# One-hot construction in the first edge pass: fused compare against an iota held in PSUM, and the PSUM layout it needs

A Trainium2 kernel in raw Bass, reviewed for correctness before it was run.

## The reference

~~~python
import numpy as np
import jax
import jax.numpy as jnp
def _softmax(x, axis=-1):
    return jax.nn.softmax(x, axis=axis)
def _gelu(x):
    return jax.nn.gelu(x, approximate=True)
def _silu(x):
    return jax.nn.silu(x)
def _sigmoid(x):
    return jax.nn.sigmoid(x)
def _layernorm(x, axis=-1, eps=1e-05):
    m = jnp.mean(x, axis=axis, keepdims=True)
    v = jnp.var(x, axis=axis, keepdims=True)
    return (x - m) / jnp.sqrt(v + eps)
def _scatter_add(tgt, idx, src, axis=0):
    return tgt.at[idx].add(src)
def _segment_sum(src, seg, n):
    return jax.ops.segment_sum(src, seg, n)
kernel_name = 'mk_gnn_preln_d2_gnn_r8_046941'
def setup_inputs(seed: int=0):
    np.random.seed(seed)
    _w = jnp.asarray
    def _rec_inputs():
        import jax
        import jax.numpy as jnp
        _gk = jax.random.key(seed)
        x = -0.0002117 + 1 * jax.random.normal(jax.random.fold_in(_gk, 1), (6250, 256), jnp.float32)
        src = jax.random.randint(jax.random.fold_in(_gk, 2), (100000,), 0, 6250, jnp.int32)
        dst = jax.random.randint(jax.random.fold_in(_gk, 3), (100000,), 0, 6250, jnp.int32)
        _o = jnp.argsort(dst, stable=True)
        src = src[_o]
        dst = dst[_o]
        edge_attr_64 = 0.000279952 + 1.00013 * jax.random.normal(jax.random.fold_in(_gk, 11), (100000, 64), jnp.float32)
        return (x, src, dst, edge_attr_64)
    x, src, dst, edge_attr_64 = _rec_inputs()
    def _L0_gnn_setup():
        import jax, jax.numpy as jnp
        import numpy as np
        N = 12500
        E = 40000
        CIN = 256
        EDIM = 64
        EEMB = 256
        H = 1024
        LN_EPS = 1e-05
        def _ln(x, g, b):
            m = jnp.mean(x, axis=-1, keepdims=True)
            v = jnp.var(x, axis=-1, keepdims=True)
            return (x - m) * jax.lax.rsqrt(v + LN_EPS) * g + b
        key = jax.random.key(seed)
        ks = jax.random.split(key, 16)
        def w(k, i, o):
            return (jax.random.normal(k, (i, o), jnp.float32) / np.sqrt(i)).astype(jnp.float32)
        return {'x': jax.random.normal(ks[0], (N, CIN), jnp.float32), 'edge_index': jax.random.randint(ks[1], (2, E), 0, N, dtype=jnp.int64), 'edge_attr': jax.random.normal(ks[2], (E, EDIM), jnp.float32), 'eps': jnp.float32(0.0), 'ee_w1': w(ks[3], EDIM, EEMB), 'ee_b1': jnp.zeros((EEMB,), jnp.float32), 'ee_w2': w(ks[4], EEMB, CIN), 'ee_b2': jnp.zeros((CIN,), jnp.float32), 'w1': w(ks[5], CIN, H), 'b1': jnp.zeros((H,), jnp.float32), 'g1': jnp.ones((H,), jnp.float32), 'be1': jnp.zeros((H,), jnp.float32), 'w2': w(ks[6], H, H), 'b2': jnp.zeros((H,), jnp.float32), 'g2': jnp.ones((H,), jnp.float32), 'be2': jnp.zeros((H,), jnp.float32), 'w3': w(ks[7], H, CIN), 'b3': jnp.zeros((CIN,), jnp.float32), 'bn_g': jnp.ones((CIN,), jnp.float32), 'bn_b': jnp.zeros((CIN,), jnp.float32)}
    _L0_gnn_all = _L0_gnn_setup()
    _L0_gnn_in = {k: v for k, v in _L0_gnn_all.items() if k in ('eps', 'ee_w1', 'ee_b1', 'ee_w2', 'ee_b2', 'w1', 'b1', 'g1', 'be1', 'w2', 'b2', 'g2', 'be2', 'w3', 'b3', 'bn_g', 'bn_b')}
    del _L0_gnn_all
    def _L1_gnn_setup():
        import jax, jax.numpy as jnp
        import numpy as np
        N = 6250
        E = 100000
        F_IN = 256
        K = 8
        F_OUT = 32
        NEG_SLOPE = 0.2
        key = jax.random.key(seed)
        k1, k2, k3, k4, k5, k6 = jax.random.split(key, 6)
        x = jax.random.normal(k1, (N, F_IN), dtype=jnp.float32)
        edge_index = jax.random.randint(k2, (2, E), 0, N, dtype=jnp.int64)
        W = jax.random.normal(k3, (F_IN, K * F_OUT), dtype=jnp.float32) * (2.0 / (F_IN + K * F_OUT)) ** 0.5
        b = jax.random.uniform(k4, (K * F_OUT,), dtype=jnp.float32)
        a_src = jax.random.normal(k5, (1, K, F_OUT), dtype=jnp.float32) * (2.0 / (K * F_OUT + 1)) ** 0.5
        a_trg = jax.random.normal(k6, (1, K, F_OUT), dtype=jnp.float32) * (2.0 / (K * F_OUT + 1)) ** 0.5
        return {'x': x, 'edge_index': edge_index, 'W': W, 'b': b, 'a_src': a_src, 'a_trg': a_trg}
    _L1_gnn_all = _L1_gnn_setup()
    _L1_gnn_in = {k: v for k, v in _L1_gnn_all.items() if k in ('W', 'b', 'a_src', 'a_trg')}
    del _L1_gnn_all
    return {'x': x, 'src': src, 'dst': dst, 'edge_attr_64': edge_attr_64, 'L0_gnn_eps': _L0_gnn_in['eps'], 'L0_gnn_ee_w1': _L0_gnn_in['ee_w1'], 'L0_gnn_ee_b1': _L0_gnn_in['ee_b1'], 'L0_gnn_ee_w2': _L0_gnn_in['ee_w2'], 'L0_gnn_ee_b2': _L0_gnn_in['ee_b2'], 'L0_gnn_w1': _L0_gnn_in['w1'], 'L0_gnn_b1': _L0_gnn_in['b1'], 'L0_gnn_g1': _L0_gnn_in['g1'], 'L0_gnn_be1': _L0_gnn_in['be1'], 'L0_gnn_w2': _L0_gnn_in['w2'], 'L0_gnn_b2': _L0_gnn_in['b2'], 'L0_gnn_g2': _L0_gnn_in['g2'], 'L0_gnn_be2': _L0_gnn_in['be2'], 'L0_gnn_w3': _L0_gnn_in['w3'], 'L0_gnn_b3': _L0_gnn_in['b3'], 'L0_gnn_bn_g': _L0_gnn_in['bn_g'], 'L0_gnn_bn_b': _L0_gnn_in['bn_b'], 'L1_gnn_W': _L1_gnn_in['W'], 'L1_gnn_b': _L1_gnn_in['b'], 'L1_gnn_a_src': _L1_gnn_in['a_src'], 'L1_gnn_a_trg': _L1_gnn_in['a_trg']}
def reference(x, src, dst, edge_attr_64, L0_gnn_eps, L0_gnn_ee_w1, L0_gnn_ee_b1, L0_gnn_ee_w2, L0_gnn_ee_b2, L0_gnn_w1, L0_gnn_b1, L0_gnn_g1, L0_gnn_be1, L0_gnn_w2, L0_gnn_b2, L0_gnn_g2, L0_gnn_be2, L0_gnn_w3, L0_gnn_b3, L0_gnn_bn_g, L0_gnn_bn_b, L1_gnn_W, L1_gnn_b, L1_gnn_a_src, L1_gnn_a_trg):
    import jax
    import jax.numpy as jnp
    def _L0_gnn_ref(x, edge_index, edge_attr, eps, ee_w1, ee_b1, ee_w2, ee_b2, w1, b1, g1, be1, w2, b2, g2, be2, w3, b3, bn_g, bn_b):
        import jax, jax.numpy as jnp
        import numpy as np
        N = 12500
        E = 40000
        CIN = 256
        EDIM = 64
        EEMB = 256
        H = 1024
        LN_EPS = 1e-05
        def _ln(x, g, b):
            m = jnp.mean(x, axis=-1, keepdims=True)
            v = jnp.var(x, axis=-1, keepdims=True)
            return (x - m) * jax.lax.rsqrt(v + LN_EPS) * g + b
        n = x.shape[0]
        sl = jnp.arange(n, dtype=edge_index.dtype)
        ei = jnp.concatenate([edge_index, jnp.stack([sl, sl], axis=0)], axis=1)
        ea = jnp.concatenate([edge_attr, jnp.zeros((n, edge_attr.shape[1]), edge_attr.dtype)], axis=0)
        src, dst = (ei[0], ei[1])
        e = jax.nn.relu(ea @ ee_w1 + ee_b1) @ ee_w2 + ee_b2
        msg = x[src] + e
        agg = jax.ops.segment_sum(msg, dst, num_segments=n)
        h = (1.0 + eps) * x + agg
        h = jax.nn.relu(_ln(h @ w1 + b1, g1, be1))
        h = jax.nn.relu(_ln(h @ w2 + b2, g2, be2))
        y = h @ w3 + b3
        out = x + y
        out = _ln(out, bn_g, bn_b)
        return jax.nn.relu(out)
    def _L1_gnn_ref(x, edge_index, W, b, a_src, a_trg):
        import jax, jax.numpy as jnp
        import numpy as np
        N = 6250
        E = 100000
        F_IN = 256
        K = 8
        F_OUT = 32
        NEG_SLOPE = 0.2
        n = x.shape[0]
        loops = jnp.arange(n, dtype=edge_index.dtype)
        src = jnp.concatenate([edge_index[0], loops])
        trg = jnp.concatenate([edge_index[1], loops])
        h_prime = (x @ W + b).reshape(n, K, F_OUT)
        h_src = jnp.sum(h_prime * a_src, axis=2)
        h_trg = jnp.sum(h_prime * a_trg, axis=2)
        e = h_src[src] + h_trg[trg]
        e = jax.nn.leaky_relu(e, negative_slope=NEG_SLOPE)
        e = e - jnp.max(e)
        exp_e = jnp.exp(e)
        denom = jax.ops.segment_sum(exp_e, trg, num_segments=n)
        alpha = exp_e / (denom[trg] + 1e-10)
        msg = h_prime[src] * alpha[:, :, None]
        out = jax.ops.segment_sum(msg, trg, num_segments=n)
        return out.reshape(n, K * F_OUT)
    edge_index = jnp.stack([src, dst])
    h = jnp.maximum(_layernorm(x, axis=-1), 0.0)
    x = x + _L0_gnn_ref(h, edge_index, edge_attr_64, L0_gnn_eps, L0_gnn_ee_w1, L0_gnn_ee_b1, L0_gnn_ee_w2, L0_gnn_ee_b2, L0_gnn_w1, L0_gnn_b1, L0_gnn_g1, L0_gnn_be1, L0_gnn_w2, L0_gnn_b2, L0_gnn_g2, L0_gnn_be2, L0_gnn_w3, L0_gnn_b3, L0_gnn_bn_g, L0_gnn_bn_b)
    h = jnp.maximum(_layernorm(x, axis=-1), 0.0)
    x = x + _L1_gnn_ref(h, edge_index, L1_gnn_W, L1_gnn_b, L1_gnn_a_src, L1_gnn_a_trg)
    return x
_drawn_inputs = setup_inputs
def setup_inputs(seed=0):
    import zlib
    import numpy as np
    out = dict(_drawn_inputs(seed))
    spreads = {'L0_gnn_ee_b1': (0.0, 0.322),
     'L0_gnn_ee_b2': (0.0, 0.1),
     'L0_gnn_b1': (0.0, 2.0),
     'L0_gnn_g1': (1.0, 0.2),
     'L0_gnn_be1': (0.0, 0.285),
     'L0_gnn_b2': (0.0, 0.1),
     'L0_gnn_g2': (1.0, 0.2),
     'L0_gnn_be2': (0.0, 0.27),
     'L0_gnn_b3': (0.0, 0.1),
     'L0_gnn_bn_g': (1.0, 0.2),
     'L0_gnn_bn_b': (0.0, 0.1)}
    factors = {'L1_gnn_a_trg': 23.262, 'L1_gnn_a_src': 3.138}
    for name, (base, spread) in spreads.items():
        noise = np.random.default_rng([zlib.crc32(name.encode()), seed]).standard_normal(out[name].shape)
        drawn = base * np.exp(spread * noise) if base else spread * noise
        out[name] = jnp.asarray(drawn.astype(out[name].dtype))
    for name, factor in factors.items():
        out[name] = (out[name] * factor).astype(out[name].dtype)
    return out
~~~

## The kernel before

This version passed the check below.

Parts that the change does not touch are left out, as marked.

~~~python
from contextlib import ExitStack
import concourse.bass as bass
from concourse import mybir
F32, F16, I32, I16 = mybir.dt.float32, mybir.dt.float16, mybir.dt.int32, mybir.dt.int16
BF16 = mybir.dt.bfloat16
ALU = mybir.AluOpType
ACT = mybir.ActivationFunctionType
AX = mybir.AxisListType.X
PE, DVE = mybir.EngineType.PE, mybir.EngineType.DVE
P = 128
N, D, E, ED, H = 6250, 256, 100000, 64, 1024
TN = 125
NT = N // TN
CB = 4
BE = CB * P
RING = 4
NB = -(-E // (BE * RING)) * RING
NBP = NB + RING
NCH = NBP * CB
KH, KD = H // P, D // P
HEADS, HD = 8, 32
TW = D + HEADS
AW = D + 2 * HEADS
LN_EPS = 1e-5
SLOPE = 0.2
GUARD = 1e-10
WS = 64.0
PG = 5
WROWS = KD + KH + KH * D // H
FAR = -1.0e30
CAP = 87.0
def build(nc, t, out):
    with ExitStack() as ctx:
        keep = Memory(nc, ctx)
        dram = {
            "tab0": nc.dram_tensor("tab0_scratch", (N, 2 * D), F16, kind="Internal").ap(),
            "tab1": nc.dram_tensor("tab1_scratch", (N, TW), F32, kind="Internal").ap(),
            "x1": nc.dram_tensor("x1_scratch", (N, D), F32, kind="Internal").ap(),
            "sched": nc.dram_tensor("sched_scratch", (2, NBP + 4), I32, kind="Internal").ap(),
            "spans": nc.dram_tensor("spans_scratch", (NBP + 4, 2), I32, kind="Internal").ap(),
        }
        sb = {"cols_in": keep.sem("cols_in")}
        for name, shape, dt in [
            ("acc", [P, NT, 2 * D], F32),
            ("ident", [P, P], F32), ("iota16", [P, TN], F16),
            ("negbase", [P, NT], F32), ("nodeid", [P, NT], F32),
            ("st", [P, NT, 2 * HEADS], F32),
            ("lneps", [P, 1], F32), ("rstd0", [P, NT], F32), ("nmr0", [P, NT], F32),
        ]:
            sb[name] = keep.sb(name, shape, dt)
        with ExitStack() as first:
# ... lines 52 to 56 left out
            with ExitStack() as edge_mlp:
                for name, shape, dt in [("ewa", [P, D], F16), ("ewb", [ED + 2, D], F16), ("dsts", [P, NCH + CB], F32)]:
                    sb[name] = Memory(nc, edge_mlp).sb(name, shape, dt)
                sb["srcs"] = sb["st"][:].rearrange("p t c -> p (t c)").bitcast(I32)
# ... lines 61 to 66 left out
class Memory:
    def __init__(self, nc, ctx):
        self.nc, self.ctx, self.sems = nc, ctx, []
    def sb(self, name, shape, dt):
        return self.ctx.enter_context(self.nc.sbuf_tensor(name, shape, dt))
    def ps(self, name, shape, dt=F32):
        return self.ctx.enter_context(self.nc.psum_tensor(name, shape, dt))
    def sem(self, name):
        self.sems.append(self.ctx.enter_context(self.nc.semaphore(name)))
        return self.sems[-1]
def prepare(nc, t, dram, sb):
    with ExitStack() as ctx:
        m = Memory(nc, ctx)
        acc, rstd, nmr = sb["acc"], sb["rstd0"], sb["nmr0"]
        CH = NT // PG
        HALF = 112
# ... lines 83 to 100 left out
        cmp_ = m.sb("cmp_", [half, 4, NT - 1], F32)
        tile = m.sb("tile", [half, 4], F32)
        sched_sb = m.sb("sched_sb", [half, 2, 2], I32)
        spans_sb = m.sb("spans_sb", [half, 2, 2], I32)
# ... lines 105 to 122 left out
        def _(sp):
# ... lines 124 to 132 left out
            for p in range(2):
                line = dram["sched"][p]
                sp.dma_start(line[1:NBP + 1].rearrange("(p j) -> p j", j=2), sched_sb[:, p, :]).then_inc(stored, 16)
                sp.dma_start(line[0:1].unsqueeze(0), sched_sb[0:1, p, 0:1]).then_inc(stored, 16)
            for c in range(CH):
                sp.wait_ge(tb_ready, c + 1)
# ... lines 139 to 144 left out
        def _(pool):
# ... lines 146 to 149 left out
            pool.iota(ithr[:], [[TN, NT - 1]], base=TN, channel_multiplier=0).then_inc(iotas, 1)
            pool.dma_start(sb["dsts"][:], t["dst_cols"]).then_inc(cols_in, 16)
            pool.memset(acc[:, 0:NT // 2, D:2 * D], 0.0)
            pool.wait_ge(ld_small, 16 * 6)
            for c in range(CH):
                pool.wait_ge(norm_ready, c + 1)
                if c >= 2:
                    pool.wait_ge(t_free, c - 1)
                pool.tensor_tensor(ht[:, c % 2], acc[0:TN, tiles(c), 0:D], b2bc[:].unsqueeze(1).broadcast_to([TN, PG, D]),
                                   ALU.add).then_inc(t_ready, 1)
            pool.wait_ge(cols_in, 16)
        @block.scalar
        def _(act):
# ... lines 163 to 182 left out
            act.wait_ge(consts, 1)
            act.activation(acc[:, NT // 2:NT, D:2 * D], sb["lneps"][:].unsqueeze(2).broadcast_to([P, NT - NT // 2, D]), ACT.Copy, scale=0.0)
            for c in range(CH + 2):
                if c >= 2:
# ... lines 187 to 195 left out
        def _(dve):
# ... lines 197 to 202 left out
            dve.wait_ge(iotas, 5)
            settled(dve.tensor_copy(sb["iota16"][:], icol[:, 0:TN]))
            settled(dve.tensor_copy(sb["negbase"][:], ineg[:]))
            settled(dve.tensor_copy(sb["nodeid"][:], inode[:]))
            settled(dve.tensor_copy(thr[:], ithr[:]))
            settled(dve.tensor_scalar(sb["ident"][:], idiag[:], 0.0, None, ALU.is_equal))
            def stats(c):
                dve.wait_ge(ld_x[c], 32)
# ... lines 211 to 213 left out
                for k in range(c * PG, (c + 1) * PG):
                    ins = dve.bn_aggr(mv[:, k, :], stat[:, k, :])
                ins.then_inc(var_ready, 1)
            def coefficients(c):
                dve.wait_ge(sd_ready, c + 1)
                settled(dve.reciprocal(rstd[0:TN, tiles(c)], rstd[0:TN, tiles(c)]))
                dve.scalar_tensor_tensor(out=nmr[0:TN, tiles(c)], in0=mv[:, tiles(c), 0], scalar=-1.0, in1=rstd[0:TN, tiles(c)],
                                         op0=ALU.mult, op1=ALU.mult).then_inc(coef_ready, 1)
            def own(c):
                h = acc[0:TN, tiles(c), 0:D]
                dve.wait_ge(t_ready, c + 1)
                settled(dve.scalar_tensor_tensor(out=h, in0=h, scalar=eps1[0:TN, :], in1=ht[:, c % 2], op0=ALU.mult, op1=ALU.add))
            def low(c):
                dve.wait_ge(hi_ready, c + 1)
                settled(dve.tensor_tensor(tb[:, c % 2, :, D:2 * D], ht[:, c % 2], tb[:, c % 2, :, 0:D], ALU.subtract))
                dve.sem_inc(tb_ready, 1)
                dve.sem_inc(t_free, 1)
            dve.wait_ge(ld_dst, 16)
            for j in range(2):
                settled(dve.tensor_reduce(ext[:, j:j + 1], drow[:, j, :], AX, ALU.min))
                settled(dve.tensor_reduce(ext[:, 2 + j:3 + j], drow[:, j, :], AX, ALU.max))
            dve.wait_ge(ld_small, 16 * 6)
            settled(dve.tensor_scalar(eps1[:], eps1[:], 1.0, None, ALU.add))
            settled(dve.tensor_copy(sb["ewa"][:], er[:]))
            settled(dve.tensor_copy(ebh[:], ebr[:]))
            settled(dve.tensor_tensor(sb["ewb"][:], ebr[:], ebh[:], ALU.subtract))
            dve.sem_inc(eb_split, 1)
            stats(0)
            coefficients(0)
            settled(dve.tensor_tensor(cmp_[:], ext[:].unsqueeze(2).broadcast_to([half, 4, NT - 1]),
                                      thr[0:half, :].unsqueeze(1).broadcast_to([half, 4, NT - 1]), ALU.is_ge))
            settled(dve.tensor_reduce(tile[:], cmp_[:], AX, ALU.add))
            settled(dve.tensor_copy(sched_sb[:, 0, :], tile[:, 0:2]))
            settled(dve.tensor_scalar(sched_sb[:, 1, :], tile[:, 2:4], 1.0, None, ALU.add))
            dve.tensor_copy(spans_sb[:], sched_sb[:].rearrange("p c j -> p j c")).then_inc(sched_ready, 1)
            for c in range(1, CH + 2):
                if c < CH:
                    stats(c)
                if c >= 2:
                    own(c - 2)
                if c < CH:
                    coefficients(c)
                if c >= 2:
                    low(c - 2)
    return range(m.sems[0].num, m.sems[-1].num + 1)
def one_hot16(dve, out, iota16, dsts, negbase, b, tile, passed=None):
    for k in range(CB):
        ins = dve.tensor_scalar(out[:, k, :], iota16[:], dsts[:, bass.ds(CB * (b + 1) + k, 1)],
                                negbase[:, bass.ds(tile, 1)], ALU.subtract, ALU.is_equal)
        if passed is not None and k == 0:
            ins.then_inc(passed, 1)
    return ins
def tiles_of(nc, engine, table, b, n):
    why = "the schedule counts the tile bounds that a dst has passed: 0 to NT - 1, and one more for ends"
    both = []
    for part, least in ((0, 0), (1, 1)):
        _, v = nc.values_load_multi_w_load_instructions(
            table[0:1, part, bass.ds(b + 1, n)], engines=[engine], min_val=least, max_val=NT - 1 + part,
            skip_runtime_bounds_check_because=why)
        both.append(v)
    return list(zip(*both))
def edges0(nc, t, dram, sb):
    with ExitStack() as ctx:
        m = Memory(nc, ctx)
        acc, iota16, negbase, ewa, ewb = sb["acc"], sb["iota16"], sb["negbase"], sb["ewa"], sb["ewb"]
        srcs = sb["srcs"]
        dsts = sb["dsts"]
        DEEP = 6
        FULL, REST = divmod(NB, DEEP)
        table = m.sb("table0", [1, 2, NBP + 4], I32)
        rows = m.sb("rows", [P, DEEP, CB, 2 * D], F16)
        ea = m.sb("ea", [P, 2, BE], F32)
        eab = m.sb("eab", [P, 2, BE], F16)
        eah = m.sb("eah", [ED + 2, 2, BE], F16)
        rh = m.sb("rh", [P, 2, CB, D], F16)
        rl = m.sb("rl", [P, 2, CB, D], F16)
        hot = m.sb("hot", [P, 3, CB, TN], F16)
        w = sb["w"]
        centred = m.sb("centred", [P, H], F32)
        wsum = m.sb("wsum", [P, 1], F32)
        wneg = m.sb("wneg", [P, 1], F32)
        wmean = m.sb("wmean", [P, WROWS], F32)
        TURNS = (NB // RING - 1) // WROWS
        assert 1 + WROWS * TURNS == NB // RING
        mlp_ps = m.ps("mlp_ps", [P, 2, CB, D])
        sum_ps = m.ps("sum_ps", [TN, 3, 2 * D])
        used_ps = m.ps("used_ps", [1, 1])
        ld_tab = m.sem("ld_tab")
        rows_ready = [m.sem(f"rows_ready{s}") for s in range(DEEP)]
        ea_ready = [m.sem(f"ea_ready{s}") for s in range(2)]
        ea_free = m.sem("ea_free")
        ones_ready = m.sem("ones_ready")
        ea_high = m.sem("ea_high")
        ea_split = m.sem("ea_split")
        mlp_done = m.sem("mlp_done")
        r_high = m.sem("r_high")
        r_split = m.sem("r_split")
        r_free = m.sem("r_free")
        rows_free = m.sem("rows_free")
        x_chain = m.sem("x_chain")
        hot_ready = m.sem("hot_ready")
        sum_done = m.sem("sum_done")
        sum_free = m.sem("sum_free")
        xhot_ready = m.sem("xhot_ready")
        xsum_done = m.sem("xsum_done")
        chain_sem = m.sem("e_chain")
        w_loaded, w_taken = m.sem("w_loaded"), m.sem("w_taken")
        wneg_ready, w_centred, w_high, w_split = m.sem("wneg_ready"), m.sem("w_centred"), m.sem("w_high"), m.sem("w_split")
        w_chain = m.sem("w_chain")
        def whole(r):
            return w[:, bass.ds(r, 1)].rearrange("p a q n -> p (a q n)").bitcast(F32)
        def half(r, q):
            return w[:, bass.ds(r, 1), q, :].rearrange("p a n -> p (a n)")
        lines = m.sem("e_lines")
        block = ctx.enter_context(nc.Block())
        @block.sync
        def _(sp):
            sp.dma_start(table[:, :, 0:NBP + 1], dram["sched"][:, 0:NBP + 1].unsqueeze(0)).then_inc(ld_tab, 16)
            def load(b, s):
                eb = t["edge_t"][bass.ds(b, 1)].rearrange("a d e -> (a d) e")
                sp.dma_start(ea[0:ED, s, :], eb).then_inc(ea_ready[s], 16)
                sp.dma_start(ea[ED:P, s, :], eb).then_inc(ea_ready[s], 16)
            def turn(i):
                for u in range(RING):
                    sp.wait_ge(ea_free, 1)
                    sp.sem_inc(ea_free, -1)
                    load(RING * i + u + 1, (u + 1) % 2)
            def load_row(r):
                sp.dma_start(whole(r), t["w_rows"][bass.ds(r, 1)].rearrange("a p n -> (a p) n")).then_inc(w_loaded, 16)
            load(0, 0)
            sp.sem_inc(ea_free, 1)
            load_row(0)
# ... lines 346 to 357 left out
        def _(pool):
            pool.memset(eah[ED:ED + 2, :, :], 1.0).then_inc(ones_ready, 1)
            for b in range(NB):
                if b >= DEEP:
                    pool.wait_ge(rows_free, b - DEEP + 1)
                for k in range(CB):
                    c = CB * b + k
                    pool.indirect_dma_start(
                        rows[:, b % DEEP, k, :], None, dram["tab0"],
                        bass.IndirectOffsetOnAxis(ap=srcs[:, c:c + 1], axis=0),
                    ).then_inc(rows_ready[b % DEEP], 16)
        @block.scalar
        def _(act):
# ... lines 371 to 384 left out
            def turn():
                for u in range(RING):
# ... lines 387 to 389 left out
                    act.sem_inc(mlp_done, -1)
                    act.wait_ge(r_free, 1)
                    act.sem_inc(r_free, -1)
                    act.activation(rh[:, s].rearrange("p k d -> p (k d)"), mlp_ps[:, s].rearrange("p k d -> p (k d)"),
                                   ACT.Relu).then_inc(r_high, 1)
            act.sem_inc(r_free, 2)
            act.sem_inc(w_split, 1)
            high_parts(0)
            turn()
            with act.Fori(0, WROWS) as r:
                with act.Fori(0, TURNS):
                    turn()
                row(r)
        @block.tensor
        def _(pe):
            def edge_mlp(s):
                pe.wait_ge(ea_split, 1)
                pe.sem_inc(ea_split, -1)
                pe.sem_inc(ea_free, 1)
                for k in range(CB):
                    e = slice(k * P, (k + 1) * P)
                    pe.matmul(mlp_ps[:, s, k, :], eab[:, s, e], ewa[:], start=True, stop=False)
                    ins = pe.matmul(mlp_ps[:, s, k, :], eah[:, s, e], ewb[:], start=False, stop=True)
                ins.then_inc(mlp_done, 1)
            def sums(out, h, ring, s):
                for k in range(CB):
                    lhs = hot[:, h, k, :]
                    pe.matmul(out[:, 0:D], lhs, rows[:, ring, k, 0:D], start=(k == 0), stop=False, skip_group_check=True)
                    pe.matmul(out[:, 0:D], lhs, rows[:, ring, k, D:2 * D], start=False, stop=False, skip_group_check=True)
                    pe.matmul(out[:, D:2 * D], lhs, rh[:, s, k, :], start=False, stop=False, skip_group_check=True)
                    ins = pe.matmul(out[:, D:2 * D], lhs, rl[:, s, k, :], start=False, stop=(k == CB - 1), skip_group_check=True)
                return ins
            pe.wait_ge(ld_tab, 16)
            pe.wait_ge(ones_ready, 1)
            pe.sem_inc(ones_ready, -1)
            pe.sem_inc(sum_free, 2)
            edge_mlp(0)
            def body(tiles, i, u):
                s = u % 2
                edge_mlp(1 - s)
                lo, end = tiles[u]
                pe.wait_ge(hot_ready, 1)
                pe.sem_inc(hot_ready, -1)
                pe.wait_ge(sum_free, 1)
                pe.sem_inc(sum_free, -1)
                pe.wait_ge(r_split, 1)
                pe.sem_inc(r_split, -1)
                pe.wait_ge(rows_ready[u], 16 * CB * (i + 1))
                sums(sum_ps[:, s, :], s, u, s).then_inc(sum_done, 1)
                with pe.If(end > lo + 1):
                    with pe.Fori(lo + 1, end):
                        pe.wait_ge(xhot_ready, 1)
                        pe.sem_inc(xhot_ready, -1)
                        sums(sum_ps[:, 2, :], 2, u, s).then_inc(xsum_done, 1)
                pe.matmul(used_ps[:], ewa[:, 0:1], ewa[:, 0:1], start=True, stop=True).then_inc(r_free, 1)
                pe.matmul(used_ps[:], ewa[:, 0:1], ewa[:, 0:1], start=True, stop=True).then_inc(rows_free, 1)
            with pe.Fori(0, FULL) as i:
                tiles = tiles_of(nc, PE, table, DEEP * i, DEEP)
                for u in range(DEEP):
                    body(tiles, i, u)
            tiles = tiles_of(nc, PE, table, DEEP * FULL, REST)
            for u in range(REST):
                body(tiles, FULL, u)
        @block.vector
        def _(dve):
            def low_parts(s):
                dve.wait_ge(ea_high, 2)
                dve.sem_inc(ea_high, -2)
                dve.tensor_tensor(eab[ED:P, s, :], ea[ED:P, s, :], eab[ED:P, s, :], ALU.subtract).then_inc(ea_split, 1)
            def add(s, lo):
                dve.wait_ge(chain_sem, 1)
                dve.sem_inc(chain_sem, -1)
                dve.wait_ge(sum_done, 1)
                dve.sem_inc(sum_done, -1)
                a = acc[0:TN, bass.ds(lo, 1), :].rearrange("p a c -> p (a c)")
                dve.tensor_tensor(a, a, sum_ps[:, s, :], ALU.add).then_inc(sum_free, 1)
            def extra_hot(b, x):
                one_hot16(dve, hot[:, 2], iota16, dsts, negbase, b, x).then_inc(xhot_ready, 1)
            def add_extra(x):
                dve.wait_ge(xsum_done, 1)
                dve.sem_inc(xsum_done, -1)
                ax = acc[0:TN, bass.ds(x, 1), :].rearrange("p a c -> p (a c)")
                dve.tensor_tensor(ax, ax, sum_ps[:, 2, :], ALU.add).then_inc(x_chain, 1)
                dve.wait_ge(x_chain, 1)
                dve.sem_inc(x_chain, -1)
            def main_hot(b, s, lo):
                one_hot16(dve, hot[:, s], iota16, dsts, negbase, b, lo, chain_sem).then_inc(hot_ready, 1)
            def low_activations(s):
                dve.wait_ge(r_high, 1)
                dve.sem_inc(r_high, -1)
                dve.scalar_tensor_tensor(out=rl[:, s].rearrange("p k d -> p (k d)"), in0=mlp_ps[:, s].rearrange("p k d -> p (k d)"),
                                         scalar=0.0, in1=rh[:, s].rearrange("p k d -> p (k d)"),
                                         op0=ALU.max, op1=ALU.subtract).then_inc(r_split, 1)
            def advance(b, s, lo, end, following):
                with dve.If(end > lo + 1):
                    extra_hot(b - 1, end - 1)
                    add(1 - s, lo)
                    low_parts(1 - s)
                    low_activations(s)
                    main_hot(b + 1, 1 - s, following)
                    add_extra(end - 1)
                    with dve.If(end > lo + 2):
                        with dve.Fori(lo + 1, end - 1) as x:
                            extra_hot(b - 1, x)
                            add_extra(x)
                with dve.Else():
                    low_parts(1 - s)
                    low_activations(s)
                    add(1 - s, lo)
                    main_hot(b + 1, 1 - s, following)
            dve.memset(wmean[:, 0:KD + KH], -WS / H)
            dve.memset(wmean[:, KD + KH:WROWS], 0.0).then_inc(w_chain, 1)
            dve.wait_ge(w_chain, 1)
            dve.sem_inc(w_chain, -1)
            dve.wait_ge(ld_tab, 16)
            main_hot(0, 0, tiles_of(nc, DVE, table, 0, 1)[0][0])
            dve.wait_ge(chain_sem, 1)
            dve.sem_inc(chain_sem, -1)
            low_parts(0)
            def turn(i):
                tiles = tiles_of(nc, DVE, table, RING * i - 1, RING + 2)
                for u in range(RING):
                    b, s = RING * i + u, u % 2
                    if u or not isinstance(i, int):
                        advance(b, s, *tiles[u], tiles[u + 2][0])
                    else:
                        low_parts(1 - s)
                        low_activations(s)
                        main_hot(b + 1, 1 - s, tiles[u + 2][0])
            def row_mean(r):
                dve.wait_ge(w_loaded, 16)
                dve.sem_inc(w_loaded, -16)
                dve.tensor_reduce(wsum[:], whole(r), AX, ALU.add).then_inc(w_chain, 1)
                dve.wait_ge(w_chain, 1)
                dve.sem_inc(w_chain, -1)
                dve.sem_inc(w_taken, 1)
                dve.tensor_tensor(wneg[:], wsum[:], wmean[:, bass.ds(r, 1)], ALU.mult).then_inc(wneg_ready, 1)
            def row_low(r):
                dve.wait_ge(w_high, 1)
                dve.sem_inc(w_high, -1)
                dve.tensor_tensor(half(r, 1), centred[:], half(r, 0), ALU.subtract).then_inc(w_split, 1)
            turn(0)
            for _ in range(4):
                dve.sem_inc(lines, 1)
            with dve.Fori(0, WROWS) as r:
                row_mean(r)
                with dve.Fori(0, TURNS) as k:
                    turn(TURNS * r + k + 1)
                row_low(r)
            lo, end = tiles_of(nc, DVE, table, NB - 1, 1)[0]
            add((NB - 1) % 2, lo)
            with dve.If(end > lo + 1):
                with dve.Fori(lo + 1, end) as x:
                    extra_hot(NB - 1, x)
                    add_extra(x)
            dve.wait_ge(w_split, 1)
def nodes(nc, t, dram, sb, stale):
    with ExitStack() as ctx:
# ... lines 548 to 586 left out
        rrow = m.sb("rrow", [TN, 2], F32)
        z_ps = [m.ps(f"z{j}_ps", [P, 2, 512]) for j in (1, 2)]
        tv_ps = m.ps("tv_ps", [P, 3, TN])
        hv_ps = m.ps("hv_ps", [P, 3, TN])
        y_ps = m.ps("y_ps", [P, D])
        gp_ps = m.ps("gp_ps", [P, 512])
        t_ps, h_ps, v_ps = tv_ps[:, 0:KD, :], hv_ps[:, 0:KD, :], [hv_ps[:, KD, :], tv_ps[:, KD, :]]
        g_ps = gp_ps[:, 0:KD * TN].rearrange("p (k n) -> p k n", n=TN)
# ... lines 595 to 630 left out
        def one(ap, i):
            return ap[bass.ds(i, 1)].rearrange("a p c -> (a p) c")
        def bodies(eng, body):
            first, last = 4, NT - 2
# ... lines 635 to 667 left out
        def _(pool):
            def turnable(i, p):
                pool.tensor_copy(ur[:, p, :], acc[0:TN, bass.ds(i, 1), :].rearrange("p a c -> p (a c)")).then_inc(ur_ready, 1)
            turnable(0, 0)
            turnable(1, 1)
# ... lines 673 to 684 left out
            def body(i, p):
# ... lines 686 to 690 left out
                if has(i, 0):
                    pool.tensor_copy(acc[0:TN, bass.ds(i, 1), 0:TW].rearrange("p a c -> p (a c)"), zero[0:TN, :].broadcast_to([TN, TW]))
                if has(i, 0):
                    folded(0)
# ... lines 695 to 710 left out
        def _(pe):
            def turn(i, p):
# ... lines 713 to 716 left out
                ins.then_inc(t_done, 1)
            def products(out, hi, lo, whi, wlo, n, ks=None, rows=False):
                for k in ks or range(n):
                    for q, (x_, w_) in enumerate(((hi, whi), (lo, whi), (hi, wlo))):
# ... lines 721 to 735 left out
            def output(ks):
                return products(y_ps[0:TN, 0:D], lambda k: ah[1][:, 0, k, :], lambda k: al[1][:, 0, k, :],
                                lambda k: w3(k, 0), lambda k: w3(k, 1), KH, ks, rows=True)
            def variance(j):
                pe.wait_ge(ssq_ready[j], 1)
                pe.sem_inc(ssq_ready[j], -1)
                pe.matmul(v_ps[j], ones[:], ssq[j][:], start=True, stop=True).then_inc(var_done[j], 1)
            pe.sem_inc(y_free, 1)
            pe.sem_inc(p_free, 1)
            def make_h(i, p):
                pe.wait_ge(v1_read, 1)
                pe.sem_inc(v1_read, -1)
                for j in range(KD):
                    f = slice(j * P, (j + 1) * P)
                    pe.matmul(h_ps[:, j, :], w2e[:, 0, f], rt[:, 0, :], start=True, stop=False)
                    own = pe.matmul(h_ps[:, j, :], ur[:, p, f], ident[0:TN, 0:TN], start=False, stop=False)
                    if j == KD - 1:
# ... lines 753 to 755 left out
            def bias_sums():
                pe.wait_ge(ld_cols, 16)
                pe.wait_ge(ones_ready, 1)
                pe.matmul(y_ps[:, 0:KH], ones[:], cols["b1"][:], start=True, stop=True)
                pe.matmul(y_ps[:, KH:2 * KH], ones[:], cols["b2"][:], start=True, stop=True).then_inc(csum_done, 1)
            def scores():
                pe.wait_ge(ld_att, 32)
# ... lines 763 to 829 left out
        def _(act):
# ... lines 831 to 855 left out
            def squares():
# ... lines 857 to 860 left out
                act.activation(a[0][:], z[0][:], ACT.Square).then_inc(sq_ready[0], 1)
            def activated(j, g, be, between=None):
                act.wait_ge(zn_ready[j], 1)
                act.sem_inc(zn_ready[j], -1)
# ... lines 865 to 880 left out
            def body(i, p):
# ... lines 882 to 905 left out
                if has(i, 2):
                    act.wait_ge(hx_ready[p], 16)
                    act.sem_inc(hx_ready[p], -16)
                    act.activation(hx[:, p, 0, :], hx[:, p, 1, :], ACT.Relu, bias=sb["nmr0"][0:TN, bass.ds(i - 2, 1)],
                                   scale=sb["rstd0"][0:TN, bass.ds(i - 2, 1)]).then_inc(h0_ready, 1)
                if has(i, 1):
                    biased(1, "b2", 1)
# ... lines 913 to 917 left out
        def _(dve):
# ... lines 919 to 955 left out
            def squares():
                dve.wait_ge(z2_ready, 1)
                dve.sem_inc(z2_ready, -1)
                dve.tensor_tensor(a[1][:], z[1][:], z[1][:], ALU.mult).then_inc(sq_ready[1], 1)
            def scaled(j, read=None):
                dve.wait_ge(sd_ready[j], 1)
                dve.sem_inc(sd_ready[j], -1)
# ... lines 963 to 966 left out
                dve.sem_inc(chain_sem, -1)
                dve.tensor_tensor(z[j][:], z[j][:], rstd[j][:].unsqueeze(1).broadcast_to([P, KH, TN]), ALU.mult).then_inc(zn_ready[j], 1)
            def low(j, slot):
                dve.wait_ge(ah_ready[j], 1)
                dve.sem_inc(ah_ready[j], -1)
                dve.tensor_tensor(al[j][:, slot], a[j][:], ah[j][:, slot], ALU.subtract).then_inc(chain_sem, 1)
                dve.wait_ge(chain_sem, 1)
                dve.sem_inc(chain_sem, -1)
# ... lines 975 to 992 left out
            def low_h():
                dve.wait_ge(hh_ready, 1)
                dve.sem_inc(hh_ready, -1)
                dve.scalar_tensor_tensor(out=hl[:], in0=h_ps, scalar=1.0 / WS, in1=hh[:],
                                         op0=ALU.mult, op1=ALU.subtract).then_inc(h_split, 1)
            low_h()
            score_parts()
            def body(i, p):
# ... lines 1001 to 1055 left out
                if has(i, 4):
                    dve.tensor_copy(sb["st"][0:TN, bass.ds(i - 4, 1), :].rearrange("p a c -> p (a c)"), prow[:, D:AW]).then_inc(st_kept, 1)
                if isinstance(i, int) and i == 0:
                    scores_kept()
            bodies(dve, body)
def split3(dve, chain_sem, x, parts, rest):
    dve.tensor_copy(parts[0], x).then_inc(chain_sem, 1)
    dve.wait_ge(chain_sem, 1)
    dve.sem_inc(chain_sem, -1)
    dve.tensor_tensor(rest, x, parts[0], ALU.subtract).then_inc(chain_sem, 1)
    dve.wait_ge(chain_sem, 1)
    dve.sem_inc(chain_sem, -1)
    dve.tensor_copy(parts[1], rest).then_inc(chain_sem, 1)
    dve.wait_ge(chain_sem, 1)
    dve.sem_inc(chain_sem, -1)
    dve.tensor_tensor(parts[2], rest, parts[1], ALU.subtract).then_inc(chain_sem, 1)
    dve.wait_ge(chain_sem, 1)
    dve.sem_inc(chain_sem, -1)
# ... lines 1074 to 1082 left out
def edges1(nc, t, dram, sb, keep):
# ... lines 1084 to 1087 left out
    with ExitStack() as ctx:
# ... lines 1089 to 1091 left out
        KT = TN + 1
        TC = 2 * HEADS
        PAIR = RING // 2
        DEEP = 2 * RING
# ... lines 1096 to 1146 left out
        LAST = NB // RING - 1
# ... lines 1148 to 1167 left out
        def _(sp):
            sp.dma_start(srcs[:], t["src_cols"]).then_inc(ld_idx, 16)
            dst_rows = t["dst_flat"].rearrange("(b r e) -> b (r e)", r=PAIR, e=BE)
            def load(pair, h):
                sp.dma_start(dstb[:, h * PAIR:(h + 1) * PAIR, :].rearrange("p r e -> p (r e)"),
                             dst_rows[bass.ds(pair, 1)].broadcast_to([P, PAIR * BE])).then_inc(dstb_ready[h], 16)
            load(0, 0)
            sp.dma_start(table[:, 0:NBP + 1, :], dram["spans"][0:NBP + 1, :].unsqueeze(0)).then_inc(ld_tab, 16)
            load(1, 1)
            x1_v, fits = dram["x1"].rearrange("(t p) c -> p t c", p=TN), 2 * D - TW
            tab_v = dram["tab1"].rearrange("(t p) c -> p t c", p=TN)
            def load_x1(tiles):
                sp.dma_start(acc[0:TN, tiles, TW:2 * D], x1_v[:, tiles, 0:fits]).then_inc(ld_x1, 16)
                sp.dma_start(x1_tail[:, tiles, :], x1_v[:, tiles, fits:D]).then_inc(ld_x1, 16)
            def load_self(tile):
                sp.dma_start(hs[:], tab_v[:, bass.ds(tile, 1), 0:D].rearrange("p a c -> p (a c)")).then_inc(hs_ready, 16)
            load_self(NT - 1)
            load_x1(slice(LAST + 1, NT))
# ... lines 1186 to 1199 left out
        def _(pool):
            pool.dma_start(dsts[:], t["dst_cols"]).then_inc(ld_dst, 16)
            pool.wait_ge(ld_idx, 16)
            for b in range(NB):
                if b >= DEEP:
                    pool.wait_ge(rows_free, b - DEEP + 1)
                for k in range(CB):
                    c = CB * b + k
# ... lines 1208 to 1212 left out
        def _(act):
            act.activation(tiny[:], sb["lneps"][0:1, :], ACT.Exp)
            def exponents(s, row):
                act.activation(feat[:, row, :, D:TW], d[:, s], ACT.Exp)
                act.activation(p_ps[:], d[:, s], ACT.Exp).then_inc(p_ready, 1)
            def scaled(tile, heads):
                for h in heads:
                    f = slice(h * HD, (h + 1) * HD)
# ... lines 1221 to 1247 left out
        def _(pe):
            def targets(out, h, tile, first):
                for k in range(CB):
                    lhs = hot_t[0:KT, h, k * P:(k + 1) * P]
# ... lines 1252 to 1265 left out
            def other_sums(row, lo, end):
                with pe.If(end > lo + 1):
                    with pe.Fori(lo + 1, end):
                        pe.wait_ge(xhot_ready, 1)
                        pe.sem_inc(xhot_ready, -1)
                        sums(sum_ps[2], RING, row).then_inc(xsum_done, 1)
            def prepared(s, row, lo, end):
                targets(ht_ps[s], row, lo, True)
                other_targets(ht_ps[s], lo, end)
                pe.matmul(used_ps[:], ident[:, 0:1], ident[:, 0:1], start=True, stop=True).then_inc(ht_done, 1)
            pe.wait_ge(smax_in, 1)
            pe.sem_inc(smax_in, -1)
            pe.transpose(sum_ps[0][0:HEADS, 0:TN], part[:], ident[0:TN, 0:TN]).then_inc(smax_turned, 1)
            pe.wait_ge(diag_ready, 1)
            pe.sem_inc(diag_ready, -1)
            pe.matmul(sum_ps[1][:, 0:HEADS], ones[:, 0:TN], diag[:], start=True, stop=True).then_inc(smax_done, 1)
            pe.wait_ge(ld_tab, 16)
            pe.wait_ge(trg_ready, 1)
# ... lines 1284 to 1316 left out
        def _(dve):
# ... lines 1318 to 1321 left out
            def slot_of(slot):
                return rows[:, bass.ds(slot, 1)].rearrange("p a k c -> p (a k) c")
            def node_hot(slot, row, tile):
                return dve.tensor_scalar(hot_t[0:KT, slot, :], dstb[0:KT, row, :], nid[0:KT, bass.ds(tile, 1)], None, ALU.is_equal)
            def first_hot(row, lo):
# ... lines 1327 to 1340 left out
            def weighted(u, slot):
                p = p_ps[:].unsqueeze(3).broadcast_to([P, CB, HEADS, HD])
                return dve.tensor_tensor(feat[:, u, :, 0:D].rearrange("p k (h f) -> p k h f", h=HEADS),
                                         slot_of(slot)[:, :, 0:D].rearrange("p k (h f) -> p k h f", h=HEADS), p, ALU.mult)
            def add(slot, tile):
                a = acc[0:TN, bass.ds(tile, 1), 0:TW].rearrange("p a c -> p (a c)")
                return dve.tensor_tensor(a, a, sum_ps[slot][:], ALU.add)
            def add_self(tile):
                dve.wait_ge(hs_scaled, 1)
                dve.sem_inc(hs_scaled, -1)
                a = acc[0:TN, bass.ds(tile, 1), 0:D].rearrange("p a c -> p (a c)")
                dve.tensor_tensor(a, a, hs[:], ALU.add).then_inc(hs_free, 1)
            def edge_hot(slot, b, tile):
                at = dsts[:, bass.ds(CB * (b + 1), CB)].unsqueeze(2).broadcast_to([P, CB, TN])
                return dve.scalar_tensor_tensor(out=hot[:, slot], in0=at, scalar=negbase[:, bass.ds(tile, 1)],
                                                in1=iota_ps[:].unsqueeze(1).broadcast_to([P, CB, TN]),
                                                op0=ALU.add, op1=ALU.is_equal)
            def extra_hot(b, x):
                edge_hot(RING, b, x).then_inc(xhot_ready, 1)
            def add_extra(x):
                dve.wait_ge(xsum_done, 1)
# ... lines 1362 to 1411 left out
            def body_of(spans, half):
                def body(i, u):
# ... lines 1414 to 1416 left out
                    def usual():
# ... lines 1418 to 1435 left out
                        if has(i, u, 1):
                            await_(dve, e_ready, i, u, 1, 2)
                            shifted(following, 1 - s).then_inc(d_ready, 1)
                            edge_hot(following, b + 1, spans[u + 2][0]).then_inc(rows_free, 1)
                        if u == RING - 2:
                            dve.tensor_tensor(maxima[:], maxima[:], e[:], ALU.max).then_inc(max_read, 1)
# ... lines 1442 to 1494 left out
def finish(nc, t, dram, sb, maxima, selfmax, ctrg, x1_tail, out):
    with ExitStack() as ctx:
# ... lines 1497 to 1504 left out
        FB = 5
# ... lines 1506 to 1509 left out
        ON_ACT = (3, 6, 9)
# ... lines 1511 to 1515 left out
        HALF = 112
# ... lines 1517 to 1539 left out
        def _(pe):
# ... lines 1541 to 1544 left out
            pe.sem_inc(mrow_ready, -1)
            pe.matmul(top_ps[:], ones[:], mrow[:], start=True, stop=True).then_inc(top_done, 1)
        @block.vector
        def _(dve):
# ... lines 1549 to 1581 left out
_PLAIN = ["x", "L0_gnn_eps", "L0_gnn_ee_w1", "L0_gnn_ee_b1", "L0_gnn_ee_w2", "L0_gnn_ee_b2", "L1_gnn_W"]
_COLS = ["L0_gnn_b1", "L0_gnn_g1", "L0_gnn_be1", "L0_gnn_b2", "L0_gnn_g2", "L0_gnn_be2",
         "L1_gnn_a_src", "L1_gnn_a_trg", "L1_gnn_b", "L0_gnn_ee_b1"]
_ROWS = ["L0_gnn_b3", "L0_gnn_bn_g", "L0_gnn_bn_b", "L1_gnn_b"]
def kernel(**inputs):
# ... lines 1587 to 1606 left out
    t = {n: nc.dram_tensor(n, v.shape, mybir.dt.from_np(v.dtype), kind="ExternalInput").ap() for n, v in a.items()}
    out = nc.dram_tensor("out", (N, D), F32, kind="ExternalOutput").ap()
# ... lines 1609 to 1612 left out
~~~

## The change

The first edge pass builds its fp16 one-hot matrices with four `tensor_scalar` instructions per block, one per 128 edges. The new `one_hot16` handles two groups at a time with `scalar_tensor_tensor`, computing `dst + negbase == iota`, the same form the second edge pass uses. That halves the Vector instructions per block. The iota row is copied once into PSUM as fp32. It shares the eighth PSUM bank, `last_ps`, with the one-element target of the marker matmuls.

~~~diff
--- before.py
+++ after.py
@@ -255,12 +255,13 @@
                     coefficients(c)
                 if c >= 2:
                     low(c - 2)
     return range(m.sems[0].num, m.sems[-1].num + 1)
-def one_hot16(dve, out, iota16, dsts, negbase, b, tile, passed=None):
-    for k in range(CB):
-        ins = dve.tensor_scalar(out[:, k, :], iota16[:], dsts[:, bass.ds(CB * (b + 1) + k, 1)],
-                                negbase[:, bass.ds(tile, 1)], ALU.subtract, ALU.is_equal)
+def one_hot16(dve, out, iota_ps, dsts, negbase, b, tile, passed=None):
+    for k in range(0, CB, 2):
+        at = dsts[:, bass.ds(CB * (b + 1) + k, 2)].unsqueeze(2).broadcast_to([P, 2, TN])
+        ins = dve.scalar_tensor_tensor(out=out[:, k:k + 2, :], in0=at, scalar=negbase[:, bass.ds(tile, 1)],
+                                       in1=iota_ps.unsqueeze(1).broadcast_to([P, 2, TN]), op0=ALU.add, op1=ALU.is_equal)
         if passed is not None and k == 0:
             ins.then_inc(passed, 1)
     return ins
 def tiles_of(nc, engine, table, b, n):
@@ -296,9 +297,10 @@
         TURNS = (NB // RING - 1) // WROWS
         assert 1 + WROWS * TURNS == NB // RING
         mlp_ps = m.ps("mlp_ps", [P, 2, CB, D])
         sum_ps = m.ps("sum_ps", [TN, 3, 2 * D])
-        used_ps = m.ps("used_ps", [1, 1])
+        last_ps = m.ps("last_ps", [P, 512])
+        used_ps, iota_ps = last_ps[0:1, 0:1], last_ps[:, 128:128 + TN]
         ld_tab = m.sem("ld_tab")
         rows_ready = [m.sem(f"rows_ready{s}") for s in range(DEEP)]
         ea_ready = [m.sem(f"ea_ready{s}") for s in range(2)]
         ea_free = m.sem("ea_free")
@@ -440,10 +442,10 @@
                     with pe.Fori(lo + 1, end):
                         pe.wait_ge(xhot_ready, 1)
                         pe.sem_inc(xhot_ready, -1)
                         sums(sum_ps[:, 2, :], 2, u, s).then_inc(xsum_done, 1)
-                pe.matmul(used_ps[:], ewa[:, 0:1], ewa[:, 0:1], start=True, stop=True).then_inc(r_free, 1)
-                pe.matmul(used_ps[:], ewa[:, 0:1], ewa[:, 0:1], start=True, stop=True).then_inc(rows_free, 1)
+                pe.matmul(used_ps, ewa[:, 0:1], ewa[:, 0:1], start=True, stop=True).then_inc(r_free, 1)
+                pe.matmul(used_ps, ewa[:, 0:1], ewa[:, 0:1], start=True, stop=True).then_inc(rows_free, 1)
             with pe.Fori(0, FULL) as i:
                 tiles = tiles_of(nc, PE, table, DEEP * i, DEEP)
                 for u in range(DEEP):
                     body(tiles, i, u)
@@ -463,18 +465,18 @@
                 dve.sem_inc(sum_done, -1)
                 a = acc[0:TN, bass.ds(lo, 1), :].rearrange("p a c -> p (a c)")
                 dve.tensor_tensor(a, a, sum_ps[:, s, :], ALU.add).then_inc(sum_free, 1)
             def extra_hot(b, x):
-                one_hot16(dve, hot[:, 2], iota16, dsts, negbase, b, x).then_inc(xhot_ready, 1)
+                one_hot16(dve, hot[:, 2], iota_ps, dsts, negbase, b, x).then_inc(xhot_ready, 1)
             def add_extra(x):
                 dve.wait_ge(xsum_done, 1)
                 dve.sem_inc(xsum_done, -1)
                 ax = acc[0:TN, bass.ds(x, 1), :].rearrange("p a c -> p (a c)")
                 dve.tensor_tensor(ax, ax, sum_ps[:, 2, :], ALU.add).then_inc(x_chain, 1)
                 dve.wait_ge(x_chain, 1)
                 dve.sem_inc(x_chain, -1)
             def main_hot(b, s, lo):
-                one_hot16(dve, hot[:, s], iota16, dsts, negbase, b, lo, chain_sem).then_inc(hot_ready, 1)
+                one_hot16(dve, hot[:, s], iota_ps, dsts, negbase, b, lo, chain_sem).then_inc(hot_ready, 1)
             def low_activations(s):
                 dve.wait_ge(r_high, 1)
                 dve.sem_inc(r_high, -1)
                 dve.scalar_tensor_tensor(out=rl[:, s].rearrange("p k d -> p (k d)"), in0=mlp_ps[:, s].rearrange("p k d -> p (k d)"),
@@ -496,8 +498,9 @@
                     low_parts(1 - s)
                     low_activations(s)
                     add(1 - s, lo)
                     main_hot(b + 1, 1 - s, following)
+            dve.tensor_copy(iota_ps, iota16[:])
             dve.memset(wmean[:, 0:KD + KH], -WS / H)
             dve.memset(wmean[:, KD + KH:WROWS], 0.0).then_inc(w_chain, 1)
             dve.wait_ge(w_chain, 1)
             dve.sem_inc(w_chain, -1)
~~~

## The check

The check is the build for the chip, then a run in the instruction-level simulator with its race detector on. The run must end, and the outputs must be finite and agree with the reference within bounds. The ways it can end:

A. it passes
B. a data race: two accesses to the same memory (SBUF, PSUM or DRAM) that nothing orders, a PSUM bank conflict among them
C. a semaphore race: a wait that different increments can meet, or an increment or clear that is not ordered with a wait and can change what the wait sees
D. deadlock or hang: instructions wait on each other for ever, whether the build finds the cycle, the simulator stops, or the run times out
E. NaN or inf turns up in an output or on the way
F. wrong values: finite, but they differ from the reference by more than the check allows
G. a read of memory that was never written or still holds another tile's data, or an access out of bounds
H. the build refuses the kernel: no space, an operand or instruction that the hardware rules do not allow, or a check of the builder such as low-precision accumulation
I. the chip stops the program with an error

## The review, before the run

**Least trusted: the bank behind `last_ps`.** PSUM is now full. `mlp_ps` takes 2·4·256·4 B = 8 KiB (4 banks), `sum_ps` takes 3 banks, and `last_ps` [P, 512] fp32 takes the eighth. `used_ps = last_ps[0:1, 0:1]` and `iota_ps = last_ps[:, 128:128 + TN]` therefore lie in one bank and share quadrant 0.

The Tensor engine writes `used_ps` twice per block, in the matmuls that carry `r_free` and `rows_free`. The Vector engine reads `iota_ps` in every `main_hot` and `extra_hot`. The columns are disjoint, so no byte is corrupted, and `start=True` clears status bits rather than data. However, the Trainium skill's PSUM page makes the unit of conflict bank × quadrant, not address, and says a Tensor write against a Vector read there is an error.

So an order between the two is needed. Consider the reads of `main_hot(b+1)` inside `advance(b)`:
- Marker of block b-2: it precedes `sums(b-1)` in Tensor order, and `add(1 - s, lo)` waits for that `sum_done`. Ordered.
- Marker of block b-1: it is issued after the `sums(b-1)` whose `sum_done` releases the Vector engine. Nothing on the Vector side waits for it. `low_activations(s)` waits for `r_high` of block b. With `act.sem_inc(r_free, 2)` as the starting credit, that needs only markers up to b-2. Unordered.
- Marker of block b: it needs `hot_ready(b)`, `r_split(b)` and a `sum_free` token. There are two initial credits, so adds up to b-2 suffice. All of these are given before `main_hot(b+1)` starts. Unordered.
- Marker of block b+1: it needs `hot_ready(b+1)`, so it comes after the reads. Ordered.

Two marker pairs are thus free against each one-hot build. The first case is already in `turn(0)`: after `low_activations(0)` posts `r_split`, the Tensor engine may run `sums(0)` and its markers while the Vector engine runs `main_hot(1)`. `extra_hot(b - 1, end - 1)` runs even before `add`, so it is also free against markers of b-2.

The old version read `iota16` from SBUF, and `used_ps` had no other reader or writer in its bank. Elsewhere the file seems to respect bank sharing. In `nodes`, `make_h` waits on `v1_read` before writing `h_ps`, which shares `hv_ps` with `v_ps[0]` at different columns.

**Initial write of `iota_ps`.** `dve.tensor_copy(iota_ps, iota16[:])` has no increment of its own. The later memset carries `w_chain`, and the wait on it covers the earlier in-order instruction. The first marker follows `hot_ready(0)`, so it is after the copy. Safe.

**Arithmetic.** Old: `iota - dst == negbase`. New: `dst + negbase == iota`. These are the same for integers this small in fp32. The iota widens exactly from fp16 to fp32.

**Shapes and operands.** `range(0, CB, 2)` gives k = 0 and 2. `at`, `iota_ps` and `out[:, k:k + 2, :]` are all [P, 2, TN]. There is one PSUM input, one SBUF input and a pointer scalar, as in `edge_hot`. The PSUM write is fp32. The `dsts` columns reached are the same as before.

**Semaphore counts.** `passed` goes on the k = 0 instruction and `hot_ready` on the k = 2 one, so each is still +1 per block. `r_free` and `rows_free` are unchanged. `chain_sem` on the first build instruction still implies the preceding `add` has finished.

**Reuse of `hot`.** Slot 1 - s is rewritten only after `sum_done(b-1)`. Slot 2 is rewritten only after `xsum_done`. Both are unchanged.

**Remaining doubt.** The run passes only if the race detector looks at byte overlap in PSUM and not at banks. No numeric, deadlock or build fault appears in the shown lines.

Chances: A 0.18, B 0.73, C 0.01, D 0.01, E 0.01, F 0.02, G 0.01, H 0.02, I 0.01.

Forecast: B

## The result

The version failed with a data race.

~~~text
PsumBankConflict: PSUM bank conflict (core 0): PE WRITE(last_ps) and the earlier DVE READ(last_ps) both use PSUM bank 7, partitions 0-31, and nothing orders them: the earlier instruction is DVE instruction #169 and engine PE is only synchronized with DVE instructions through #167. Two engines may not access one 2048-byte PSUM bank within the same 32-partition quadrant at the same time, reads included and whether or not their bytes overlap (here partitions 0-127 on DVE and 0-0 on PE): the bank is one single-ported RAM per partition and the hardware does not arbitrate. On trn2 the NEFF runs to completion and NRT reports TRAINIUM_NC_ERROR_TYPE_PSUM_COLLISION (NRT_EXEC_COMPLETED_WITH_ERR, code 1004), a colliding read can return corrupted data and a colliding Activation or DVE write is mostly dropped; measured for every pairing of a PE write, an Activation read or write and a DVE read or write in one block, clean across quadrants and across banks. Order the two with a semaphore wait, or put them on different banks. (neuron-cc's scheduler fences such pairs, in a pass concourse does not run; Tile serializes the accesses to each PSUM bank.)
Prior Instruction I-4317 : DVE TensorScalarPtr out=[dt.float16@hot_set+750:[[1500, 128], [1, 250]]] in=[dt.float32@dsts_set+10:[[804, 128], [1, 2], [0, 125]], dt.float32@negbase_set:R[DVE_tmp_4315][[50, 128], [1, 1]], dt.float32@last_ps_set+128:[[512, 128], [0, 2], [1, 125]]] op0=AluOpType.add reverse0=False op1=AluOpType.is_equal reverse1=False apply_transpose=False is_tensor_scalar_addr=False is_scalar_tensor_tensor=True is_tensor_tensor_scan=False negate_second_output=False  update:S[hot_ready]++1
Current Instruction I-3629 :  PE Matmult out=[dt.float32@last_ps_set:[[512, 1], [1, 1]]] in=[dt.float16@ewa_set:[[256, 128], [1, 1]], dt.float16@ewa_set:[[256, 128], [1, 1]]] start_tensor_calc=True stop_tensor_calc=True tile_size=(128, 32) tile_position=(0, 0)  update:S[r_free]++1
~~~

## The repair

A later version passed the same check. Against the failing version:

~~~diff
--- before.py
+++ after.py
@@ -250,23 +250,23 @@
                 if c < CH:
                     stats(c)
                 if c >= 2:
                     own(c - 2)
                 if c < CH:
                     coefficients(c)
                 if c >= 2:
                     low(c - 2)
     return range(m.sems[0].num, m.sems[-1].num + 1)
-def one_hot16(dve, out, iota_ps, dsts, negbase, b, tile, passed=None):
+def one_hot16(dve, out, iota16, dsts, negbase, b, tile, passed=None):
     for k in range(0, CB, 2):
         at = dsts[:, bass.ds(CB * (b + 1) + k, 2)].unsqueeze(2).broadcast_to([P, 2, TN])
         ins = dve.scalar_tensor_tensor(out=out[:, k:k + 2, :], in0=at, scalar=negbase[:, bass.ds(tile, 1)],
-                                       in1=iota_ps.unsqueeze(1).broadcast_to([P, 2, TN]), op0=ALU.add, op1=ALU.is_equal)
+                                       in1=iota16[:].unsqueeze(1).broadcast_to([P, 2, TN]), op0=ALU.add, op1=ALU.is_equal)
         if passed is not None and k == 0:
             ins.then_inc(passed, 1)
     return ins
 def tiles_of(nc, engine, table, b, n):
     why = "the schedule counts the tile bounds that a dst has passed: 0 to NT - 1, and one more for ends"
     both = []
     for part, least in ((0, 0), (1, 1)):
         _, v = nc.values_load_multi_w_load_instructions(
             table[0:1, part, bass.ds(b + 1, n)], engines=[engine], min_val=least, max_val=NT - 1 + part,
@@ -292,20 +292,19 @@
         w = sb["w"]
         centred = m.sb("centred", [P, H], F32)
         wsum = m.sb("wsum", [P, 1], F32)
         wneg = m.sb("wneg", [P, 1], F32)
         wmean = m.sb("wmean", [P, WROWS], F32)
         TURNS = (NB // RING - 1) // WROWS
         assert 1 + WROWS * TURNS == NB // RING
         mlp_ps = m.ps("mlp_ps", [P, 2, CB, D])
         sum_ps = m.ps("sum_ps", [TN, 3, 2 * D])
-        last_ps = m.ps("last_ps", [P, 512])
-        used_ps, iota_ps = last_ps[0:1, 0:1], last_ps[:, 128:128 + TN]
+        used_ps = m.ps("used_ps", [1, 1])
         ld_tab = m.sem("ld_tab")
         rows_ready = [m.sem(f"rows_ready{s}") for s in range(DEEP)]
         ea_ready = [m.sem(f"ea_ready{s}") for s in range(2)]
         ea_free = m.sem("ea_free")
         ones_ready = m.sem("ones_ready")
         ea_high = m.sem("ea_high")
         ea_split = m.sem("ea_split")
         mlp_done = m.sem("mlp_done")
         r_high = m.sem("r_high")
@@ -437,20 +436,20 @@
                 pe.wait_ge(r_split, 1)
                 pe.sem_inc(r_split, -1)
                 pe.wait_ge(rows_ready[u], 16 * CB * (i + 1))
                 sums(sum_ps[:, s, :], s, u, s).then_inc(sum_done, 1)
                 with pe.If(end > lo + 1):
                     with pe.Fori(lo + 1, end):
                         pe.wait_ge(xhot_ready, 1)
                         pe.sem_inc(xhot_ready, -1)
                         sums(sum_ps[:, 2, :], 2, u, s).then_inc(xsum_done, 1)
-                pe.matmul(used_ps, ewa[:, 0:1], ewa[:, 0:1], start=True, stop=True).then_inc(r_free, 1)
-                pe.matmul(used_ps, ewa[:, 0:1], ewa[:, 0:1], start=True, stop=True).then_inc(rows_free, 1)
+                pe.matmul(used_ps[:], ewa[:, 0:1], ewa[:, 0:1], start=True, stop=True).then_inc(r_free, 1)
+                pe.matmul(used_ps[:], ewa[:, 0:1], ewa[:, 0:1], start=True, stop=True).then_inc(rows_free, 1)
             with pe.Fori(0, FULL) as i:
                 tiles = tiles_of(nc, PE, table, DEEP * i, DEEP)
                 for u in range(DEEP):
                     body(tiles, i, u)
             tiles = tiles_of(nc, PE, table, DEEP * FULL, REST)
             for u in range(REST):
                 body(tiles, FULL, u)
         @block.vector
         def _(dve):
@@ -460,28 +459,28 @@
                 dve.tensor_tensor(eab[ED:P, s, :], ea[ED:P, s, :], eab[ED:P, s, :], ALU.subtract).then_inc(ea_split, 1)
             def add(s, lo):
                 dve.wait_ge(chain_sem, 1)
                 dve.sem_inc(chain_sem, -1)
                 dve.wait_ge(sum_done, 1)
                 dve.sem_inc(sum_done, -1)
                 a = acc[0:TN, bass.ds(lo, 1), :].rearrange("p a c -> p (a c)")
                 dve.tensor_tensor(a, a, sum_ps[:, s, :], ALU.add).then_inc(sum_free, 1)
             def extra_hot(b, x):
-                one_hot16(dve, hot[:, 2], iota_ps, dsts, negbase, b, x).then_inc(xhot_ready, 1)
+                one_hot16(dve, hot[:, 2], iota16, dsts, negbase, b, x).then_inc(xhot_ready, 1)
             def add_extra(x):
                 dve.wait_ge(xsum_done, 1)
                 dve.sem_inc(xsum_done, -1)
                 ax = acc[0:TN, bass.ds(x, 1), :].rearrange("p a c -> p (a c)")
                 dve.tensor_tensor(ax, ax, sum_ps[:, 2, :], ALU.add).then_inc(x_chain, 1)
                 dve.wait_ge(x_chain, 1)
                 dve.sem_inc(x_chain, -1)
             def main_hot(b, s, lo):
-                one_hot16(dve, hot[:, s], iota_ps, dsts, negbase, b, lo, chain_sem).then_inc(hot_ready, 1)
+                one_hot16(dve, hot[:, s], iota16, dsts, negbase, b, lo, chain_sem).then_inc(hot_ready, 1)
             def low_activations(s):
                 dve.wait_ge(r_high, 1)
                 dve.sem_inc(r_high, -1)
                 dve.scalar_tensor_tensor(out=rl[:, s].rearrange("p k d -> p (k d)"), in0=mlp_ps[:, s].rearrange("p k d -> p (k d)"),
                                          scalar=0.0, in1=rh[:, s].rearrange("p k d -> p (k d)"),
                                          op0=ALU.max, op1=ALU.subtract).then_inc(r_split, 1)
             def advance(b, s, lo, end, following):
                 with dve.If(end > lo + 1):
                     extra_hot(b - 1, end - 1)
@@ -493,19 +492,18 @@
                     with dve.If(end > lo + 2):
                         with dve.Fori(lo + 1, end - 1) as x:
                             extra_hot(b - 1, x)
                             add_extra(x)
                 with dve.Else():
                     low_parts(1 - s)
                     low_activations(s)
                     add(1 - s, lo)
                     main_hot(b + 1, 1 - s, following)
-            dve.tensor_copy(iota_ps, iota16[:])
             dve.memset(wmean[:, 0:KD + KH], -WS / H)
             dve.memset(wmean[:, KD + KH:WROWS], 0.0).then_inc(w_chain, 1)
             dve.wait_ge(w_chain, 1)
             dve.sem_inc(w_chain, -1)
             dve.wait_ge(ld_tab, 16)
             main_hot(0, 0, tiles_of(nc, DVE, table, 0, 1)[0][0])
             dve.wait_ge(chain_sem, 1)
             dve.sem_inc(chain_sem, -1)
             low_parts(0)
~~~

## Which parts matter

Each of these was run through the same check:

- only the part of the repair at lines 446 to 447 (from `pe.matmul(used_ps, ewa[:, 0:1], ewa[:, 0:1], start=True, stop=True).th`) of the failing version: failed with a data race, as before
- the repair without its part at lines 301 to 302 (from `last_ps = m.ps("last_ps", [P, 512])`) of the failing version: passed the check

## Why

**The lines.** `used_ps, iota_ps = last_ps[0:1, 0:1], last_ps[:, 128:128 + TN]` puts two things in one PSUM bank. The marker matmuls that carry `r_free` and `rows_free` write column 0 of partition 0. Every `one_hot16` call reads columns 128 to 252 of all 128 partitions through `in1=iota_ps.unsqueeze(1)...`. The columns differ, but bank 7 and partitions 0-31 are common to both, and that is the unit the tool names.

**The event, counted out.** The earlier instruction writes `hot_set+750`. One slot of `hot` holds 4·125 = 500 elements, so this is slot 1, k = 2. It reads `dsts_set+10`, and 4·(b + 1) + 2 = 10 gives b = 1. It updates `hot_ready`. It is therefore the second instruction of `main_hot(1)`, issued in `turn(0)` at u = 0.

In code order the Vector engine there runs `low_parts(1)`, `low_activations(0)`, then the two instructions of `main_hot(1)`. If #169 is the second of those, #168 is the first and #167 fits `low_activations(0)`, which posts `r_split`.

The matmul carries `r_free`. It can only be block 0's. Before block 1's markers the Tensor engine waits for the `hot_ready` that #169 itself posts, which would have synchronized it with #169. Block 0's marker needs `ea_split` from `low_parts(1)` (through `edge_mlp(1)`), `hot_ready` of block 0, a `sum_free` credit from `pe.sem_inc(sum_free, 2)`, `r_split` of block 0 and the gathered rows. All that the Vector engine posts of these is available by #167.

From there, once the rows have arrived, the Tensor engine is free to run `sums` and the markers while the Vector engine builds the one-hot for block 1. Nothing on either side makes one wait for the other.

**The repair.** The callers pass `iota16`, and `one_hot16` reads `in1=iota16[:]...` from SBUF. The Vector engine then no longer reads the bank that the markers write. This cures the conflict; it does not merely hide it. The two-group `scalar_tensor_tensor` form stays and passes, so the fused compare was not the fault.

The runs of parts fit this:
- Only the change from `used_ps` to `used_ps[:]` in the two matmuls failed as before, so it is notation.
- The repair without its change to the `last_ps` lines passed. Keeping a whole-bank tensor, with an `iota_ps` view that nothing uses, is harmless; restoring `used_ps = m.ps("used_ps", [1, 1])` is tidying.

What remains is the switch of operand in `one_hot16` and its two callers, and the removal of `dve.tensor_copy(iota_ps, iota16[:])`. By reading, that copy alone was ordered: it precedes `main_hot(0)`, and the first marker waits for `hot_ready`. Removing it is a consequence of the switch. Keeping it with the switch was not run.

**Not settled.** The tool reported one pair. By reading, block b-1's markers are also unordered against `main_hot(b+1)` where block b-1 spans at most two tiles, and block b-2's against `extra_hot(b - 1, end - 1)`; no run shows these. A repair that kept the iota in PSUM and added waits was not run.

## On a chip

Yes, where the two accesses overlap in time: the Trainium skill's page on PSUM (Partial Sum Buffer) says a Tensor write against a Vector read of one bank and quadrant raises a collision error even at disjoint columns, the run ending with status 1004, and that colliding reads mostly return wrong data. A wrong iota value could spoil a one-hot matrix and so a segment sum. How often the overlap would occur in this kernel is not shown.

## The review in hindsight

The review forecast B and had the cause. The deciding step was to treat bank × quadrant as the unit and ask, marker by marker, what orders each one against `main_hot(b+1)`. Its concrete case was the one reported: "after `low_activations(0)` posts `r_split`, the Tensor engine may run `sums(0)` and its markers while the Vector engine runs `main_hot(1)`."

One sentence is too mild. "The columns are disjoint, so no byte is corrupted" holds for the stored bytes, but a colliding read can still deliver wrong values, as the tool message says. Another claims too much: "Two marker pairs are thus free against each one-hot build" passes over blocks that span several tiles. Their markers also wait for `xhot_ready`, which orders such a block b's markers after `main_hot(b+1)`. Neither affected the forecast.

## What to carry to other kernels

When a change parks a long-lived constant in spare columns of a PSUM bank, list every other access to that bank in any 32-partition quadrant the constant covers, dummy matmuls included, and find the wait that orders each pair of accesses from different engines. Disjoint columns do not count as separation. A matmul used only to carry a semaphore increment is still a PSUM write. If the constant also exists in SBUF, reading it there removes the pair, as the run of the repair shows.
